# A change to a kernel

A Trainium2 kernel in raw Bass. Each change is traced through the code before it is run; then its result is given, and at the end why.

## The inputs

From the reference program:

~~~python
kernel_name = 'mk_adaln_ffn_d1_seqx_r4_c2a1fe'
_drawn_inputs = setup_inputs
def setup_inputs(seed: int=0):
    np.random.seed(seed)
    _w = jnp.asarray
    def _rec_inputs():
        import jax
        import jax.numpy as jnp
        _rk = jax.random.key(seed)
        x = -0.000125 + 0.9999 * jax.random.normal(jax.random.fold_in(_rk, 1), (8, 256, 1024), jnp.float32)
        _lenS = 256 - jax.random.randint(jax.random.fold_in(_rk, 7), (8,), 0, max(1, 256 // 4) + 1, jnp.int32)
        _lenS2 = 256 - jax.random.randint(jax.random.fold_in(_rk, 8), (8,), 0, max(1, 256 // 4) + 1, jnp.int32)
        itok_B_0_7 = jax.random.randint(jax.random.fold_in(_rk, 11), (8,), 0, 8, jnp.int32)
        return (x, itok_B_0_7)
    x, itok_B_0_7 = _rec_inputs()
    def _L0_cond_setup():
        import jax, jax.numpy as jnp
        import numpy as np
        TOP_K = 2
        LANG_BIAS = 5.0
        SCALING = 32.0 / 16.0
        LANGUAGE_PAD_ID = -1
        key = jax.random.key(seed)
        ks = jax.random.split(key, 6)
        B, T, D, O, E, R = (4, 512, 1024, 1024, 8, 16)
        x = jax.random.normal(ks[0], (B, T, D), dtype=jnp.float32)
        language_ids = jax.random.randint(ks[1], (B,), 0, E).astype(jnp.int64)
        W = jax.random.normal(ks[2], (O, D), dtype=jnp.float32) * (1.0 / np.sqrt(D))
        Wr = jax.random.normal(ks[3], (E, D), dtype=jnp.float32) * (1.0 / np.sqrt(D))
        A = jax.random.normal(ks[4], (E, R, D), dtype=jnp.float32) * (1.0 / np.sqrt(D))
        Bm = jax.random.normal(ks[5], (O, R), dtype=jnp.float32) * 0.0
        Bm = jnp.broadcast_to(Bm, (E, O, R)) + jax.random.normal(ks[5], (E, O, R), dtype=jnp.float32) * 0.02
        return {'x': x, 'language_ids': language_ids, 'W': W, 'Wr': Wr, 'A': A, 'B': Bm}
    _L0_cond_all = _L0_cond_setup()
    _L0_cond_in = {k: v for k, v in _L0_cond_all.items() if k in ('W', 'Wr', 'A', 'B')}
    del _L0_cond_all
    def _L0_ffn_setup():
        import jax, jax.numpy as jnp
        import numpy as np
        HD, M = (1024, 3584)
        key = jax.random.key(seed)
        k_x, k_g, k_u, k_d = jax.random.split(key, 4)
        scale = 1.0 / np.sqrt(HD)
        x = jax.random.normal(k_x, (4, 512, HD), dtype=jnp.float16)
        W_gate = jax.random.normal(k_g, (M, HD), dtype=jnp.float16) * jnp.float16(scale)
        W_up = jax.random.normal(k_u, (M, HD), dtype=jnp.float16) * jnp.float16(scale)
        W_down = jax.random.normal(k_d, (HD, M), dtype=jnp.float16) * jnp.float16(1.0 / np.sqrt(M))
        return {'x': x, 'W_gate': W_gate, 'W_up': W_up, 'W_down': W_down}
    _L0_ffn_all = _L0_ffn_setup()
    _L0_ffn_in = {k: v for k, v in _L0_ffn_all.items() if k in ('W_gate', 'W_up', 'W_down')}
    del _L0_ffn_all
    return {'x': x, 'itok_B_0_7': itok_B_0_7, 'L0_cond_W': _L0_cond_in['W'], 'L0_cond_Wr': _L0_cond_in['Wr'], 'L0_cond_A': _L0_cond_in['A'], 'L0_cond_B': _L0_cond_in['B'], 'L0_ffn_W_gate': _L0_ffn_in['W_gate'], 'L0_ffn_W_up': _L0_ffn_in['W_up'], 'L0_ffn_W_down': _L0_ffn_in['W_down']}
def setup_inputs(seed=0):
    import zlib
    import numpy as np
    out = dict(_drawn_inputs(seed))
    spreads = {}
    factors = {'L0_cond_Wr': 4.671}
    for name, (base, spread) in spreads.items():
        noise = np.random.default_rng([zlib.crc32(name.encode()), seed]).standard_normal(out[name].shape)
        drawn = base * np.exp(spread * noise) if base else spread * noise
        out[name] = jnp.asarray(drawn.astype(out[name].dtype))
    for name, factor in factors.items():
        out[name] = (out[name] * factor).astype(out[name].dtype)
    return out
~~~

## The kernel

This version passes the check below. Lines that stand in the diff are not repeated here, as marked.

~~~python
from contextlib import ExitStack
import concourse.bass as bass
from concourse import mybir
P = 128
BANK = 512
T = 512
TT = T // P
ALU = mybir.AluOpType
ACT = mybir.ActivationFunctionType
AX = mybir.AxisListType
F32 = mybir.dt.float32
F16 = mybir.dt.float16
I32 = mybir.dt.int32
U32 = mybir.dt.uint32
ABSMAX = bass.bass_isa.ReduceOp.absmax
LANG_BIAS = 5.0
LORA_SCALING = 2.0
EXP_ONE = 1 << 23
EXP_MASK = 0x7F800000
EXP_BIAS = 127
# ... lines 21 to 26 stand in the diff
WMAX_SLOTS = 3
WORK = 3
XR = 2
OUT = 3
def adaln_ffn(nc, xT, ids, W, WrT, AT, BT, Wg, Wu, Wd, outT):
    NB, _, KC, _ = xT.shape
    OC = W.shape[0]
    MC = Wg.shape[0]
    NBATCH = ids.shape[1]
    ER = AT.shape[2]
    E = WrT.shape[2]
    R = ER // E
    TILES = NB * TT
    PER_BATCH = TILES // NBATCH
    RC = ER + E
    K = KC * P
    K_LOG = K.bit_length() - 1
# ... lines 44 to 57 stand in the diff
        def sem(name):
            return ctx.enter_context(nc.semaphore(name))
        gu_banks = ctx.enter_context(nc.psum_tensor("gu_banks", [P, 4, BANK], F32))
        mix_banks = ctx.enter_context(nc.psum_tensor("mix_banks", [P, 4, BANK], F32))
        x_sb = sb("x_sb", [P, 2, KC, T], F32)
        w_sb = sb("w_sb", [P, OC, KC, P], F32)
        ar_sb = sb("ar_sb", [P, KC, RC], F32)
        bt_sb = sb("bt_sb", [ER, OC * P], F32)
        gu_ring = sb("gu_ring", [P, GU_SLOTS, 2, KC, P], F16)
        down_ring = sb("down_ring", [P, DOWN_SLOTS, MC, P], F16)
        y_hi = sb("y_hi", [P, KC, T], F16)
        y_lo = sb("y_lo", [P, KC, T], F16)
        h_hi = sb("h_hi", [P, MC, T], F16)
        h_lo = sb("h_lo", [P, MC, T], F16)
        work = sb("work", [P, WORK, T], F32)
        y_max = sb("y_max", [P, T], F32)
        y_s = sb("y_s", [P, T], F32)
        y_inv = sb("y_inv", [P, T], F32)
        out_inv = sb("out_inv", [P, 2, T], F32)
        xr = sb("xr", [P, XR, T], F32)
# ... lines 78 to 83 stand in the diff
        ids_f = sb("ids_f", [P, NBATCH], F32)
        bias = sb("bias", [P, TILES, E], F32)
        logit = sb("logit", [P, TT, E], F32)
        top = sb("top", [P, TT, 8], F32)
        top_at = sb("top_at", [P, TT, 8], U32)
        at_f = sb("at_f", [P, TT, 2], F32)
        diff = sb("diff", [P, TT], F32)
        ex = sb("ex", [P, TT], F32)
        den = sb("den", [P, TT], F32)
        wts = sb("wts", [P, TT, 2], F32)
        gate = sb("gate", [P, 2, TT, E], F32)
        wmax_part = sb("wmax_part", [P, MC], F32)
        wmax = sb("wmax", [P, 4], F32)
        y_raw = gu_ring[:].rearrange("p s g k j -> p (s g k j)").bitcast(F32).rearrange(
            "p (k t) -> p k t", k=KC)
# ... lines 99 to 107 stand in the diff
        d_xr = [sem(f"d_xr{i}") for i in range(XR)]
        d_out = [sem(f"d_out{i}") for i in range(OUT)]
        s_zero, s_ident, s_experts, s_bias = sem("s_zero"), sem("s_ident"), sem("s_experts"), sem("s_bias")
        s_route = sem("s_route")
        s_diff = sem("s_diff")
        s_exp = sem("s_exp")
        s_hg = sem("s_hg")
        s_tr = sem("s_tr")
# ... lines 116 to 121 stand in the diff
        s_ysc = sem("s_ysc")
        s_ylo = sem("s_ylo")
        s_scale = sem("s_scale")
        s_wred = sem("s_wred")
        s_wown = sem("s_wown")
        s_wall = sem("s_wall")
        s_g, s_u = sem("s_g"), sem("s_u")
        s_gs = sem("s_gs")
        s_silu = sem("s_silu")
        s_prod = sem("s_prod")
        s_h = sem("s_h")
        s_hi = sem("s_hi")
        s_rest = sem("s_rest")
        s_lo = sem("s_lo")
        s_d = sem("s_d")
        s_dlo = sem("s_dlo")
        s_dsum = sem("s_dsum")
        s_dun = sem("s_dun")
        s_out = sem("s_out")
        s_chain = sem("s_chain")
        def mix_plan():
            freed = [None] * 4
            at = 0
            plan = {}
            def take(key, n, done):
                nonlocal at
                banks = [(at + i) % 4 for i in range(n)]
                plan[key] = (banks, [freed[k] for k in banks if freed[k]])
# ... lines 150 to 179 stand in the diff
                    sp.wait_ge(s_wred, i - WMAX_SLOTS + 1)
                at = (i % WMAX_SLOTS) * wmax_chunk
                half = wmax_chunk // 2
                for side, src in enumerate((Wg, Wu)):
                    dst = down_flat[:, at + side * half:at + (side + 1) * half]
                    sp.dma_start(dst, src[i].rearrange("p k j -> p (k j)")).then_inc(
                        d_wmax[i % WMAX_SLOTS], 16)
            def load_gu(b, m):
                n = MC * b + m
                slot = n % GU_SLOTS
                if m < GU_SLOTS:
                    sp.wait_ge(s_ylo, KC * b + 2 * slot + 2)
                else:
                    sp.wait_ge(s_u, n - GU_SLOTS + 1)
                for side, src in enumerate((Wg, Wu)):
                    sp.dma_start(gu_ring[:, slot, side], src[m]).then_inc(d_gu[slot], 16)
            def load_down(b, o):
                d = OC * b + o
                if d < DOWN_SLOTS:
                    sp.wait_ge(s_wred, MC)
                else:
                    sp.wait_ge(s_d, d - DOWN_SLOTS + 1)
                sp.dma_start(down_ring[:, d % DOWN_SLOTS], Wd[o]).then_inc(d_down[d % DOWN_SLOTS], 16)
            def load_xr(d):
                if d >= XR:
                    sp.wait_ge(s_out, d - XR + 1)
                sp.dma_start(xr[:, d % XR], xT[d // OC, :, d % OC]).then_inc(d_xr[d % XR], 16)
            def store(d):
# ... lines 208 to 230 stand in the diff
                load_xr(OC * b + 1)
                for o in range(OC):
                    d = OC * b + o
                    if o + 2 < OC:
                        load_down(b, o + 2)
# ... lines 236 to 241 stand in the diff
        def _(pe):
            def take_mix(key):
                banks, frees = mix[key]
                for s, v in frees:
# ... lines 246 to 265 stand in the diff
                (k0,) = take_mix(("turn", b))
# ... lines 267 to 292 stand in the diff
                        bank = 2 * side + n % 2
                        for k in range(KC):
                            if m == 0 and side == 0:
                                pe.wait_ge(s_ylo, KC * b + k + 1)
                            for i, part in enumerate((y_hi, y_lo)):
                                mm = nc.tensor.matmul(gu_banks[:, bank, :], gu_ring[:, slot, side, k, :],
                                                      part[:, k, :], start=(k == 0 and i == 0),
                                                      stop=(k == KC - 1 and i == 1))
                        mm.then_inc(done, 1)
            def down(b):
                for o in range(OC):
                    d = OC * b + o
                    slot = d % DOWN_SLOTS
                    pe.wait_ge(d_down[slot], 16 * (d // DOWN_SLOTS + 1))
                    bhi, blo = take_mix(("down", d))
                    for m in range(MC):
                        if o == 0:
                            pe.wait_ge(s_lo, MC * b + m + 1)
                        for bank, part in ((bhi, h_hi), (blo, h_lo)):
# ... lines 312 to 319 stand in the diff
            def step(ins):
                count[0] += 1
                ins.then_inc(s_chain, 1)
                dve.wait_ge(s_chain, count[0])
            V = nc.vector
            def wide(ap, n):
                return ap.unsqueeze(2).broadcast_to([P, ap.shape[1], n])
            def setup():
                dve.wait_ge(d_ids, 16)
                step(V.tensor_copy(ids_f[:], ids_sb[:]))
                dve.wait_ge(s_experts, E)
                out4 = bias[:].rearrange("p (b t) e -> p b t e", b=NBATCH)
                for t in range(PER_BATCH):
                    step(V.tensor_tensor(out4[:, :, t, :],
                                         experts[:].unsqueeze(1).broadcast_to([P, NBATCH, E]),
# ... lines 335 to 341 stand in the diff
                    step(V.max(top[:, t, :], logit[:, t, :]))
                for t in range(TT):
                    step(V.max_index(top_at[:, t, :], top[:, t, :], logit[:, t, :]))
                V.tensor_tensor(diff[:], top[:, :, 1], top[:, :, 0], ALU.subtract).then_inc(s_diff, 1)
                step(V.tensor_copy(at_f[:], top_at[:, :, 0:2]))
                iota = experts[:].unsqueeze(1).broadcast_to([P, TT, E])
                for i in range(2):
                    step(V.tensor_tensor(gate[:, i], iota, wide(at_f[:, :, i], E), ALU.is_equal))
                dve.wait_ge(s_exp, b + 1)
                step(V.tensor_scalar(den[:], ex[:], 1.0, None, ALU.add))
                step(V.reciprocal(den[:], den[:]))
                step(V.tensor_scalar(wts[:, :, 0], den[:], LORA_SCALING, None, ALU.mult))
                step(V.tensor_tensor(wts[:, :, 1], wts[:, :, 0], ex[:], ALU.mult))
                for i in range(2):
                    step(V.tensor_tensor(gate[:, i], gate[:, i], wide(wts[:, :, i], E), ALU.mult))
                step(V.tensor_tensor(gate[:, 0], gate[:, 0], gate[:, 1], ALU.add))
                if b:
                    dve.wait_ge(s_tr, b)
                for t in range(TT):
                    ins = V.tensor_tensor(hg[:, t, :].rearrange("p (e r) -> p e r", e=E),
                                          banks[:, t, 0:ER].rearrange("p (e r) -> p e r", e=E),
                                          wide(gate[:, 0, t, :], R), ALU.mult)
                ins.then_inc(s_hg, 1)
            def reduce_weights(i):
                dve.wait_ge(d_wmax[i % WMAX_SLOTS], 32 * (i // WMAX_SLOTS + 1))
                at = (i % WMAX_SLOTS) * wmax_chunk
                V.tensor_reduce(wmax_part[:, i:i + 1], down_flat[:, at:at + wmax_chunk], AX.X, ALU.max,
                                apply_absolute_value=True).then_inc(s_wred, 1)
# ... lines 370 to 397 stand in the diff
                    V.tensor_tensor(y_raw[:, k, :], y_raw[:, k, :], y_s[:], ALU.mult).then_inc(s_ysc, 1)
                def rest_chunk(k):
                    dve.wait_ge(s_yhi, KC * b + k + 1)
                    V.tensor_tensor(y_lo[:, k, :], y_raw[:, k, :], y_hi[:, k, :],
                                    ALU.subtract).then_inc(s_ylo, 1)
                scale_chunk(0)
                for k in range(KC):
                    if k + 1 < KC:
# ... lines 406 to 413 stand in the diff
                    step(V.tensor_scalar(wmax[:, 1:2], wmax[:, 1:2], WMAX_FLOOR, None, ALU.max))
                    wbits = wmax[:].bitcast(I32)
                    step(V.tensor_scalar(wbits[:, 1:2], wbits[:, 1:2], EXP_MASK, None, ALU.bitwise_and))
                    step(V.tensor_scalar(wbits[:, 2:3], wbits[:, 1:2], -2.0,
                                         float((3 * EXP_BIAS + C_LOG) * EXP_ONE), ALU.mult, ALU.add))
# ... lines 419 to 430 stand in the diff
                    tile = work[:, n % WORK, :]
                    dve.wait_ge(s_g, n + 1)
# ... lines 433 to 443 stand in the diff
                    tile = o_sb[:, d % OUT, :]
# ... lines 445 to 471 stand in the diff
            def gateup(b):
                if b:
                    act.wait_ge(s_d, OC * b)
                for m in range(MC):
                    n = MC * b + m
                    tile = work[:, n % WORK, :]
                    act.wait_ge(s_gs, n + 1)
                    S.activation(tile, tile, ACT.Silu).then_inc(s_silu, 1)
                    act.wait_ge(s_h, n + 1)
# ... lines 481 to 487 stand in the diff
                    if d >= OUT:
# ... lines 489 to 496 stand in the diff
            G.memset(ident[:], 0.0).then_inc(s_zero, 1)
            pool.wait_ge(s_zero, 1)
            G.affine_select(out=ident[:], in_=ident[:], compare_op=ALU.not_equal, fill=1.0, base=0,
# ... lines 500 to 506 stand in the diff
                    pool.wait_ge(s_wown, 1)
                    G.partition_all_reduce(wmax[:, 1:2], wmax[:, 0:1], P, ABSMAX).then_inc(s_wall, 1)
            def gateup(b):
                pool.wait_ge(s_scale, b + 1)
                for m in range(MC):
                    n = MC * b + m
# ... lines 513 to 518 stand in the diff
                    tile = o_sb[:, d % OUT, :]
                    pool.wait_ge(s_dsum, d + 1)
                    G.tensor_tensor(tile, tile, out_inv[:, b % 2, :], ALU.mult).then_inc(s_dun, 1)
# ... lines 522 to 530 stand in the diff
    import concourse.bacc as bacc
    from concourse.bass_utils import run_bass_kernel_spmd
    x, W, Wr, A, B = (np.asarray(a) for a in (x, L0_cond_W, L0_cond_Wr, L0_cond_A, L0_cond_B))
    Wg, Wu, Wd = (np.asarray(a) for a in (L0_ffn_W_gate, L0_ffn_W_up, L0_ffn_W_down))
    D = x.shape[-1]
    NB, KC = x.shape[0] * x.shape[1] // T, D // P
    E, R, _ = A.shape
    def stationary(w):
        o, i = w.shape
        return w.reshape(o // P, P, i // P, P).transpose(0, 3, 2, 1)
    arrays = {
        "xT": x.reshape(NB, T, KC, P).transpose(0, 3, 2, 1),
        "ids": np.asarray(itok_B_0_7).reshape(1, -1),
        "W": stationary(W),
        "WrT": Wr.reshape(E, KC, P).transpose(2, 1, 0),
        "AT": A.reshape(E * R, KC, P).transpose(2, 1, 0),
        "BT": B.transpose(0, 2, 1).reshape(E * R, -1),
        "Wg": stationary(Wg),
        "Wu": stationary(Wu),
        "Wd": stationary(Wd),
    }
    arrays = {k: np.ascontiguousarray(v) for k, v in arrays.items()}
    nc = bacc.Bacc("TRN2", target_bir_lowering=False, num_devices=1)
    args = [nc.dram_tensor(k, v.shape, mybir.dt.from_np(v.dtype), kind="ExternalInput").ap()
            for k, v in arrays.items()]
    args.append(nc.dram_tensor("outT", (NB, P, KC, T), F32, kind="ExternalOutput").ap())
    adaln_ffn(nc, *args)
    r = run_bass_kernel_spmd(nc, [arrays], core_ids=[0])
    got = r.results[0]["outT"]
    return got.transpose(0, 3, 2, 1).reshape(x.shape)
~~~

## The check

Each version is built for the chip and then run in the instruction-level simulator with its race detector on. The run must end, and the outputs must be finite and agree with the reference within bounds. A version can fail by a data race, a semaphore race, a deadlock, NaN or inf, wrong values, a read of memory that it has not written, or a refusal by the build. The simulator fills memory that was never written with NaN and refuses most reads of bytes that still belong to an earlier tile.

## Change 1, to the kernel above

~~~diff
--- before.py
+++ after.py
@@ -21,6 +21,8 @@
 Y_TOP = 14
 LO_SHIFT = 2.0 ** 11
 Y_FLOOR = 2.0 ** -60
+YS_FLOOR = 2.0 ** -20
+XW_FLOOR = 2.0 ** -30
 WMAX_FLOOR = 2.0 ** -14
 GU_SLOTS = 4
 DOWN_SLOTS = 2
@@ -44,14 +46,48 @@
     assert K == 1 << K_LOG and ER == P and OC == KC
     assert KC * T * 4 == GU_SLOTS * 2 * KC * P * 2
     C_LOG = Y_TOP + 1 - 2 * (K_LOG + Y_TOP + 2)
-    PHASES = [("route", 0), ("base", 0), ("route", 1)]
-    for b in range(NB):
-        PHASES.append(("gateup", b))
+    NATIVE = OC // 2
+    MID = OC // 2
+    PHASES = [("route", 0), ("base", 0, 0, MID), ("route", 1), ("base", 0, MID, OC), ("settle", 0),
+              ("base", 1, 0, NATIVE), ("gateup", 0)]
+    for b in range(1, NB):
+        start = NATIVE if b == 1 else 0
+        mid = (start + OC) // 2
         if b + 1 < NB:
-            PHASES.append(("base", b + 1))
-        if b + 2 < NB:
-            PHASES.append(("route", b + 2))
-        PHASES.append(("down", b))
+            PHASES += [("base", b, start, mid), ("route", b + 1), ("base", b, mid, OC)]
+        else:
+            PHASES += [("base", b, start, OC)]
+        PHASES += [("settle", b), ("down", b - 1), ("gateup", b)]
+    PHASES += [("down", NB - 1)]
+    def in_f32(b, o):
+        return b == 0 or (b == 1 and o < NATIVE)
+    def split_chunks(b, o):
+        return OC * (b - 1) - NATIVE + o + 1
+    W_UNITS = OC * KC * P // T
+    U_PER_O = KC * P // T
+    K_PER_U = KC // U_PER_O
+    O_ORDER = [(NATIVE + i) % OC for i in range(OC)]
+    def units(b):
+        w = [("W", (o, j)) for o in O_ORDER for j in range(U_PER_O)] if b == 1 else []
+        return [("x", k) for k in range(KC)] + w
+    def units_before(b):
+        return sum(len(units(i)) for i in range(1, b))
+    def slots(b):
+        per = 2 if b == 1 else 1
+        maxima = ([("w_max", o) for o in range(OC)] if b == 1 else []) + [("x_max", i) for i in range(KC // 2)]
+        plan = {m: [a] for m, a in enumerate(maxima)}
+        at = len(maxima)
+        plan[at] = [("own", None)]
+        plan[at + 1] = [("all", None)]
+        plan[at + 2] = [("scale", None)]
+        us = units(b)
+        for i in range(0, len(us), per):
+            plan[at + 3 + i // per] = [("unit", units_before(b) + i + j) for j in range(per)]
+        assert max(plan) <= MC - 2
+        return plan
+    def unit_list():
+        return [u for b in range(1, NB) for u in [(b,) + u for u in units(b)]]
+    UNITS = unit_list()
     with ExitStack() as ctx:
         def sb(name, shape, dt):
             return ctx.enter_context(nc.sbuf_tensor(name, shape, dt))
@@ -78,6 +114,8 @@
         o_sb = sb("o_sb", [P, OUT, T], F32)
         hg = sb("hg", [P, TT, ER], F32)
         hgT = sb("hgT", [ER, T], F32)
+        xw_part = sb("xw_part", [P, OC + KC // 2], F32)
+        xw = sb("xw", [P, 5, 2], F32)
         ident = sb("ident", [P, P], F32)
         experts = sb("experts", [P, E], F32)
         ids_sb = sb("ids_sb", [P, NBATCH], I32)
@@ -99,9 +137,11 @@
         down_flat = down_ring[:].rearrange("p s m j -> p (s m j)")
         wmax_chunk = 2 * KC * P
         assert WMAX_SLOTS * wmax_chunk <= DOWN_SLOTS * MC * P
+        d_x0 = [sem(f"d_x0_{i}") for i in range(KC // 2)]
         d_x = [sem(f"d_x{i}") for i in range(2)]
         d_w = [sem(f"d_w{i}") for i in range(OC)]
-        d_ar, d_bt, d_ids = sem("d_ar"), sem("d_bt"), sem("d_ids")
+        d_ar = [sem(f"d_ar{i}") for i in range(2)]
+        d_bt, d_ids = sem("d_bt"), sem("d_ids")
         d_wmax = [sem(f"d_wmax{i}") for i in range(WMAX_SLOTS)]
         d_gu = [sem(f"d_gu{i}") for i in range(GU_SLOTS)]
         d_down = [sem(f"d_down{i}") for i in range(DOWN_SLOTS)]
@@ -116,6 +156,16 @@
         s_hgT = sem("s_hgT")
         s_y = sem("s_y")
         s_yraw = sem("s_yraw")
+        s_ysum = sem("s_ysum")
+        s_xwpart = sem("s_xwpart")
+        s_own = sem("s_own")
+        s_all = sem("s_all")
+        s_xw = sem("s_xw")
+        s_cmul = sem("s_cmul")
+        s_chi = sem("s_chi")
+        s_crest = sem("s_crest")
+        s_clo = sem("s_clo")
+        s_rescale = sem("s_rescale")
         s_ymax = sem("s_ymax")
         s_yall = sem("s_yall")
         s_yhi = sem("s_yhi")
@@ -150,30 +200,45 @@
                 for k in banks:
                     freed[k] = done
                 at = (at + n) % 4
-            for phase, b in PHASES:
-                if phase == "route" and b == 1:
-                    at = 0
-                    take(("route", b), 4, (s_hg, b + 1))
+            for phase, b, *span in PHASES:
                 if phase == "base":
-                    take(("turn", b), 1, (s_hgT, b + 1))
-                    for o in range(OC):
-                        take(("base", OC * b + o), 1, (s_yraw, OC * b + o + 1))
+                    if span[0] == 0 and b:
+                        take(("turn", b), 1, (s_hgT, b + 1))
+                    for o in range(*span):
+                        if in_f32(b, o):
+                            take(("base", b, o), 1, (s_yraw, OC * b + o + 1))
+                        else:
+                            take(("base", b, o), 2, (s_ysum, split_chunks(b, o)))
+                        if b == 0 and o == 0:
+                            take(("turn", b), 1, (s_hgT, b + 1))
                 if phase == "down":
-                    at += at % 2
-                    at %= 4
                     for o in range(OC):
                         take(("down", OC * b + o), 2, (s_dsum, OC * b + o + 1))
             return plan
         mix = mix_plan()
-        def route_banks(b):
-            return mix_banks if b == 1 else gu_banks
+        def x_part(b, k, part):
+            return x_sb[:, b % 2, k, :].bitcast(F16)[:, part * T:(part + 1) * T]
+        def w_unit(o, j):
+            return w_sb[:, o, j * K_PER_U:(j + 1) * K_PER_U, :].rearrange("p k j -> p (k j)")
+        def w_part(o, k, part):
+            at = part * T + (k % K_PER_U) * P
+            return w_unit(o, k // K_PER_U).bitcast(F16)[:, at:at + P]
+        def unit(c):
+            b, what, where = UNITS[c]
+            if what == "x":
+                return x_sb[:, b % 2, where, :], x_part(b, where, 0), x_part(b, where, 1), xw[:, 2, 0:1]
+            whole = w_unit(*where)
+            half = whole.bitcast(F16)
+            return whole, half[:, 0:T], half[:, T:2 * T], xw[:, 2, 1:2]
+        plans = {b: slots(b) for b in range(1, NB)}
+        def beside(b, m, action):
+            return [arg for name, arg in plans.get(b + 1, {}).get(m, []) if name == action]
         block = ctx.enter_context(nc.Block())
         @block.sync
         def _(sp):
             def load_x(b):
                 if b >= 2:
                     sp.wait_ge(s_y, OC * (b - 1))
-                    sp.wait_ge(s_route, b - 1)
                 sp.dma_start(x_sb[:, b % 2], xT[b]).then_inc(d_x[b % 2], 16)
             def load_wmax(i):
                 if i >= WMAX_SLOTS:
@@ -208,23 +273,30 @@
                 sp.wait_ge(s_out, d + 1)
                 sp.dma_start(outT[d // OC, :, d % OC], o_sb[:, d % OUT]).then_inc(d_out[d % OUT], 16)
             sp.dma_start(ids_sb[:], ids.broadcast_to([P, NBATCH])).then_inc(d_ids, 16)
-            sp.dma_start(ar_sb[:, :, 0:ER], AT).then_inc(d_ar, 16)
-            sp.dma_start(ar_sb[:, :, ER:RC], WrT).then_inc(d_ar, 16)
-            load_x(0)
+            for i in range(KC // 2):
+                if i < 2:
+                    ks = slice(0, 2) if i == 0 else slice(2, KC)
+                    sp.dma_start(ar_sb[:, ks, 0:ER], AT[:, ks]).then_inc(d_ar[i], 16)
+                    sp.dma_start(ar_sb[:, ks, ER:RC], WrT[:, ks]).then_inc(d_ar[i], 16)
+                ks = slice(2 * i, 2 * i + 2)
+                sp.dma_start(x_sb[:, 0, ks], xT[0, :, ks]).then_inc(d_x0[i], 16)
             for o in range(OC):
                 sp.dma_start(w_sb[:, o], W[o]).then_inc(d_w[o], 16)
                 if o == 0:
                     sp.dma_start(bt_sb[:], BT).then_inc(d_bt, 16)
-                if o < WMAX_SLOTS:
-                    load_wmax(o)
-            load_x(1)
-            for i in range(WMAX_SLOTS, MC):
+                if o == 3:
+                    load_x(1)
+            for i in range(MC):
                 load_wmax(i)
+            for m in range(GU_SLOTS):
+                load_gu(0, m)
             for b in range(NB):
-                for m in range(MC):
+                for m in range(GU_SLOTS, MC):
+                    if m == 2 * GU_SLOTS and 1 <= b and b + 1 < NB and b + 1 > 2:
+                        load_x(b + 1)
+                    if m == 2 * GU_SLOTS and b == 0:
+                        load_x(2)
                     load_gu(b, m)
-                if b + 2 < NB:
-                    load_x(b + 2)
                 load_down(b, 0)
                 load_down(b, 1)
                 load_xr(OC * b)
@@ -236,6 +308,9 @@
                     store(d)
                     if o + 2 < OC:
                         load_xr(d + 2)
+                    if o == 3 and b + 1 < NB:
+                        for m in range(GU_SLOTS):
+                            load_gu(b + 1, m)
             for i in range(OUT):
                 sp.wait_ge(d_out[i], 16 * len(range(i, OC * NB, OUT)))
         @block.tensor
@@ -246,20 +321,22 @@
                     pe.wait_ge(s, v)
                 return banks
             def route(b):
-                if b == 0:
-                    pe.wait_ge(d_ar, 32)
-                pe.wait_ge(d_x[b % 2], 16 * (b // 2 + 1))
-                banks = route_banks(b)
-                if b == 1:
-                    take_mix(("route", 1))
-                elif b >= 2:
+                if b >= 2:
                     pe.wait_ge(s_prod, MC * (b - 1))
-                for t in range(TT):
-                    for k in range(KC):
-                        mm = nc.tensor.matmul(banks[:, t, 0:RC], x_sb[:, b % 2, k, t * P:(t + 1) * P],
+                if b:
+                    pe.wait_ge(s_hg, b)
+                    pe.wait_ge(d_x[b % 2], 16 * ((b + b % 2) // 2))
+                for k in range(KC):
+                    if b == 0:
+                        if k in (0, 2):
+                            pe.wait_ge(d_ar[k // 2], 32)
+                        if k % 2 == 0:
+                            pe.wait_ge(d_x0[k // 2], 16)
+                    for t in range(TT):
+                        mm = nc.tensor.matmul(gu_banks[:, t, 0:RC], x_sb[:, b % 2, k, t * P:(t + 1) * P],
                                               ar_sb[:, k, :], start=(k == 0), stop=(k == KC - 1))
                 mm.then_inc(s_route, 1)
-            def base(b):
+            def turn(b):
                 pe.wait_ge(s_hg, b + 1)
                 if b == 0:
                     pe.wait_ge(s_ident, 1)
@@ -267,26 +344,49 @@
                 for t in range(TT):
                     mm = nc.tensor.transpose(mix_banks[:, k0, t * P:(t + 1) * P], hg[:, t, :], ident[:])
                 mm.then_inc(s_tr, 1)
-                for o in range(OC):
-                    if b == 0:
-                        pe.wait_ge(d_w[o], 16)
-                    (bk,) = take_mix(("base", OC * b + o))
-                    for k in range(KC):
-                        nc.tensor.matmul(mix_banks[:, bk, :], w_sb[:, o, k, :], x_sb[:, b % 2, k, :],
-                                         start=(k == 0), stop=False)
+            def base(b, first, end):
+                if first == 0 and b:
+                    turn(b)
+                def lora(o):
                     if o == 0:
                         pe.wait_ge(s_hgT, b + 1)
                         if b == 0:
                             pe.wait_ge(d_bt, 16)
-                    nc.tensor.matmul(mix_banks[:, bk, :], bt_sb[:, o * P:(o + 1) * P], hgT[:],
-                                     start=False, stop=True).then_inc(s_y, 1)
+                    nc.tensor.matmul(mix_banks[:, mix[("base", b, o)][0][0], :], bt_sb[:, o * P:(o + 1) * P],
+                                     hgT[:], start=False, stop=True,
+                                     skip_group_check=True).then_inc(s_y, 1)
+                for o in range(first, end):
+                    if b == 0:
+                        pe.wait_ge(d_w[o], 16)
+                    banks = take_mix(("base", b, o))
+                    if in_f32(b, o):
+                        for k in range(KC):
+                            nc.tensor.matmul(mix_banks[:, banks[0], :], w_sb[:, o, k, :], x_sb[:, b % 2, k, :],
+                                             start=(k == 0), stop=False, skip_group_check=True)
+                    else:
+                        if o == first:
+                            pe.wait_ge(s_clo, units_before(b + 1))
+                            if b == 1:
+                                pe.wait_ge(s_rescale, 1)
+                        for k in range(KC):
+                            for bank, wp, xp in ((0, 0, 0), (1, 0, 1), (1, 1, 0)):
+                                nc.tensor.matmul(mix_banks[:, banks[bank], :], w_part(o, k, wp), x_part(b, k, xp),
+                                                 start=(k == 0 and wp == 0),
+                                                 stop=(bank == 1 and k == KC - 1 and wp == 1),
+                                                 skip_group_check=True)
+                    if b == 0 and o == 0:
+                        turn(0)
+                    else:
+                        if b == 0 and o == 1:
+                            lora(0)
+                        lora(o)
             def gateup(b):
                 for m in range(MC):
                     n = MC * b + m
                     slot = n % GU_SLOTS
                     pe.wait_ge(d_gu[slot], 32 * (n // GU_SLOTS + 1))
-                    if m < 2:
-                        pe.wait_ge(s_hg, min(b + 2, NB) if b else 1)
+                    if m == 0:
+                        pe.wait_ge(s_hg, min(b + 2, NB))
                     for side, (done, freed) in enumerate(((s_g, s_gs), (s_u, s_prod))):
                         if n >= 2:
                             pe.wait_ge(freed, n - 1)
@@ -312,8 +412,9 @@
                             mm = nc.tensor.matmul(mix_banks[:, bank, :], down_ring[:, slot, m, :],
                                                   part[:, m, :], start=(m == 0), stop=(m == MC - 1))
                     mm.then_inc(s_d, 1)
-            for phase, b in PHASES:
-                {"route": route, "base": base, "gateup": gateup, "down": down}[phase](b)
+            for phase, b, *span in PHASES:
+                if phase != "settle":
+                    {"route": route, "base": base, "gateup": gateup, "down": down}[phase](b, *span)
         @block.vector
         def _(dve):
             count = [0]
@@ -335,7 +436,7 @@
                                          wide(ids_f[:], E), ALU.is_equal))
                 step(V.tensor_scalar(bias[:], bias[:], LANG_BIAS, None, ALU.mult))
             def route(b):
-                banks = route_banks(b)
+                banks = gu_banks
                 dve.wait_ge(s_route, b + 1)
                 step(V.tensor_tensor(logit[:], banks[:, :, ER:RC], bias[:, TT * b:TT * (b + 1), :], ALU.add))
                 for t in range(TT):
@@ -370,28 +471,43 @@
             def token_max(out, k0, k1):
                 step(V.tensor_reduce(out[:], y_raw[:, k0:k1, :].rearrange("p k t -> p t k"), AX.X,
                                      ALU.max, apply_absolute_value=True))
-            def base(b):
-                reduced = 0
-                for o in range(OC):
+            def base(b, first, end):
+                for o in range(first, end):
                     if b == 0:
                         for _ in range(3):
-                            reduce_weights(reduced)
-                            reduced += 1
+                            reduce_weights(reduced[0])
+                            reduced[0] += 1
+                    if not in_f32(b, o):
+                        dve.wait_ge(s_yraw, OC * b + o + 1)
+                        V.tensor_tensor(y_raw[:, o, :], mix_banks[:, mix[("base", b, o)][0][0], :],
+                                        y_raw[:, o, :], ALU.add).then_inc(s_ysum, 1)
                     if o == OC - 3:
+                        if b:
+                            dve.wait_ge(s_ysum, split_chunks(b, o))
                         dve.wait_ge(s_yraw, OC * b + OC - 2)
                         token_max(y_max, 0, OC - 2)
+            def settle(b):
+                if b:
+                    dve.wait_ge(s_ysum, split_chunks(b, OC - 1))
                 dve.wait_ge(s_yraw, OC * (b + 1))
                 token_max(y_inv, OC - 2, OC)
                 V.tensor_tensor(y_max[:], y_max[:], y_inv[:], ALU.max).then_inc(s_ymax, 1)
+                if b == 0:
+                    while reduced[0] < MC:
+                        reduce_weights(reduced[0])
+                        reduced[0] += 1
                 dve.wait_ge(s_yall, b + 1)
-                step(V.tensor_scalar(y_max[:], y_max[:], Y_FLOOR, None, ALU.max))
+                step(V.tensor_scalar(y_max[:], y_max[:], YS_FLOOR if b else Y_FLOOR, None, ALU.max))
                 bits = y_max[:].bitcast(I32)
                 step(V.tensor_scalar(bits, bits, EXP_MASK, None, ALU.bitwise_and))
                 if b:
                     dve.wait_ge(s_h, MC * b)
                 step(V.tensor_scalar(y_s[:].bitcast(I32), bits, -1.0,
                                      float((2 * EXP_BIAS + Y_TOP) * EXP_ONE), ALU.mult, ALU.add))
-                step(V.tensor_scalar(y_inv[:], y_max[:], 2.0 ** -Y_TOP, None, ALU.mult))
+                if b:
+                    step(V.tensor_scalar(y_inv[:], y_max[:], 2.0 ** -Y_TOP, xw[:, 4, 1:2], ALU.mult, ALU.mult))
+                else:
+                    step(V.tensor_scalar(y_inv[:], y_max[:], 2.0 ** -Y_TOP, None, ALU.mult))
                 if b:
                     dve.wait_ge(s_u, MC * b)
                 def scale_chunk(k):
@@ -406,8 +522,6 @@
                         scale_chunk(k + 1)
                     rest_chunk(k)
                 if b == 0:
-                    for i in range(reduced, MC):
-                        reduce_weights(i)
                     dve.wait_ge(s_wred, MC)
                     V.tensor_reduce(wmax[:, 0:1], wmax_part[:], AX.X, ALU.max).then_inc(s_wown, 1)
                     dve.wait_ge(s_wall, 1)
@@ -419,12 +533,32 @@
                     step(V.tensor_scalar(wbits[:, 3:4], wbits[:, 1:2], 2.0,
                                          float((-EXP_BIAS - C_LOG) * EXP_ONE), ALU.mult, ALU.add))
                 dve.wait_ge(s_ysc, KC * (b + 1))
-                step(V.tensor_scalar(y_s[:], y_s[:], wmax[:, 2:3], None, ALU.mult))
+                if b:
+                    step(V.tensor_scalar(y_s[:], y_s[:], xw[:, 4, 0:1], wmax[:, 2:3], ALU.mult, ALU.mult))
+                else:
+                    step(V.tensor_scalar(y_s[:], y_s[:], wmax[:, 2:3], None, ALU.mult))
                 if b >= 2:
                     dve.wait_ge(s_dun, OC * (b - 1))
                 V.scalar_tensor_tensor(out=out_inv[:, b % 2, :], in0=y_inv[:], scalar=wmax[:, 3:4],
                                        in1=y_inv[:], op0=ALU.mult, op1=ALU.mult).then_inc(s_scale, 1)
                 dve.wait_ge(s_scale, b + 1)
+            def piece_max(out_col, piece):
+                V.tensor_reduce(xw_part[:, out_col:out_col + 1], piece, AX.X, ALU.max,
+                                apply_absolute_value=True).then_inc(s_xwpart, 1)
+                parts[0] += 1
+            def scales(b):
+                dve.wait_ge(s_all, b)
+                step(V.tensor_scalar(xw[:, 1], xw[:, 1], XW_FLOOR, None, ALU.max))
+                bits = xw[:].bitcast(I32)
+                step(V.tensor_scalar(bits[:, 1], bits[:, 1], EXP_MASK, None, ALU.bitwise_and))
+                step(V.tensor_scalar(bits[:, 2], bits[:, 1], -1.0,
+                                     float((2 * EXP_BIAS + Y_TOP) * EXP_ONE), ALU.mult, ALU.add))
+                step(V.tensor_scalar(xw[:, 3], xw[:, 1], 2.0 ** -Y_TOP, None, ALU.mult))
+                V.tensor_tensor(xw[:, 4], xw[:, 2:4, 0], xw[:, 2:4, 1], ALU.mult).then_inc(s_xw, 1)
+                dve.wait_ge(s_xw, b)
+                if b == 1:
+                    dve.wait_ge(s_y, OC + NATIVE)
+                    V.tensor_scalar(hgT[:], hgT[:], xw[:, 4, 0:1], None, ALU.mult).then_inc(s_rescale, 1)
             def gateup(b):
                 for m in range(MC):
                     n = MC * b + m
@@ -433,11 +567,28 @@
                     if n >= WORK:
                         dve.wait_ge(s_lo, n - WORK + 1)
                     V.tensor_tensor(tile, gu_banks[:, n % 2, :], y_inv[:], ALU.mult).then_inc(s_gs, 1)
+                    for c in beside(b, m - 1, "unit"):
+                        dve.wait_ge(s_chi, c + 1)
+                        V.tensor_tensor(o_sb[:, c % OUT, :], o_sb[:, c % OUT, :], unit(c)[1],
+                                        ALU.subtract).then_inc(s_crest, 1)
                     dve.wait_ge(s_u, n + 1)
                     dve.wait_ge(s_silu, n + 1)
                     V.tensor_tensor(tile, gu_banks[:, 2 + n % 2, :], tile, ALU.mult).then_inc(s_prod, 1)
                     dve.wait_ge(s_hi, n + 1)
                     V.tensor_tensor(tile, tile, h_hi[:, m, :], ALU.subtract).then_inc(s_rest, 1)
+                    nb = b + 1
+                    for o in beside(b, m, "w_max"):
+                        piece_max(o, w_sb[:, o].rearrange("p k j -> p (k j)"))
+                    for i in beside(b, m, "x_max"):
+                        if i == 0:
+                            dve.wait_ge(d_x[nb % 2], 16 * ((nb + nb % 2) // 2))
+                        piece_max(OC + i, x_sb[:, nb % 2, 2 * i:2 * i + 2, :].rearrange("p k t -> p (k t)"))
+                    for _ in beside(b, m, "own"):
+                        dve.wait_ge(s_xwpart, parts[0])
+                        step(V.tensor_reduce(xw[:, 0, 0:1], xw_part[:, OC:], AX.X, ALU.max))
+                        V.tensor_reduce(xw[:, 0, 1:2], xw_part[:, 0:OC], AX.X, ALU.max).then_inc(s_own, 1)
+                    for _ in beside(b, m, "scale"):
+                        scales(nb)
             def down(b):
                 for o in range(OC):
                     d = OC * b + o
@@ -445,27 +596,55 @@
                     dve.wait_ge(s_dlo, d + 1)
                     V.tensor_tensor(tile, mix_banks[:, mix[("down", d)][0][0], :], tile,
                                     ALU.add).then_inc(s_dsum, 1)
+            reduced = [0]
+            parts = [0]
             setup()
-            order = list(PHASES)
-            for phase, b in order:
-                {"route": route, "base": base, "gateup": gateup, "down": down}[phase](b)
+            for phase, b, *span in PHASES:
+                {"route": route, "base": base, "settle": settle, "gateup": gateup,
+                 "down": down}[phase](b, *span)
         @block.scalar
         def _(act):
             S = nc.scalar
             def route(b):
                 act.wait_ge(s_diff, b + 1)
                 S.activation(ex[:], diff[:], ACT.Exp).then_inc(s_exp, 1)
-            def base(b):
+            def turn(b):
                 act.wait_ge(s_tr, b + 1)
                 if b:
                     act.wait_ge(s_y, OC * b)
-                S.copy(hgT[:], mix_banks[:, mix[("turn", b)][0][0], :]).then_inc(s_hgT, 1)
-                if b:
+                bank = mix_banks[:, mix[("turn", b)][0][0], :]
+                if b >= 2:
+                    act.wait_ge(s_xw, b)
+                    S.mul(hgT[:], bank, xw[:, 4, 0:1]).then_inc(s_hgT, 1)
+                else:
+                    S.copy(hgT[:], bank).then_inc(s_hgT, 1)
+            def copy_chunk(b, o):
+                y = OC * b + o
+                banks = mix[("base", b, o)][0]
+                act.wait_ge(s_y, y + 1)
+                if not in_f32(b, o):
+                    ins = S.mul(y_raw[:, o, :], mix_banks[:, banks[1], :], 1.0 / LO_SHIFT)
+                elif b:
+                    ins = S.mul(y_raw[:, o, :], mix_banks[:, banks[0], :], xw[:, 4, 0:1])
+                else:
+                    ins = S.copy(y_raw[:, o, :], mix_banks[:, banks[0], :])
+                ins.then_inc(s_yraw, 1)
+            def base(b, first, end):
+                if first == 0 and b != 1:
+                    turn(b)
+                if b == 1 and first == 0:
+                    return
+                if b and first == (NATIVE if b == 1 else 0):
                     act.wait_ge(s_u, MC * b)
-                for o in range(OC):
-                    y = OC * b + o
-                    act.wait_ge(s_y, y + 1)
-                    S.copy(y_raw[:, o, :], mix_banks[:, mix[("base", y)][0][0], :]).then_inc(s_yraw, 1)
+                    if b == 1:
+                        act.wait_ge(s_xw, 1)
+                        for o in range(NATIVE):
+                            copy_chunk(b, o)
+                for o in range(first, end):
+                    copy_chunk(b, o)
+            def settle(b):
+                if b == 0:
+                    turn(1)
                 for k in range(KC):
                     act.wait_ge(s_ysc, KC * b + k + 1)
                     S.copy(y_hi[:, k, :], y_raw[:, k, :]).then_inc(s_yhi, 1)
@@ -481,7 +660,15 @@
                     S.copy(h_hi[:, m, :], tile).then_inc(s_hi, 1)
                     act.wait_ge(s_rest, n + 1)
                     S.mul(h_lo[:, m, :], tile, LO_SHIFT).then_inc(s_lo, 1)
+                    for c in beside(b, m, "unit"):
+                        if c == units_before(b + 1):
+                            act.wait_ge(s_route, b + 2)
+                            if b == 0:
+                                act.wait_ge(s_y, OC + NATIVE)
+                        act.wait_ge(s_cmul, c + 1)
+                        S.copy(unit(c)[1], o_sb[:, c % OUT, :]).then_inc(s_chi, 1)
             def down(b):
+                act.wait_ge(s_clo, units_before(min(b + 2, NB)))
                 for o in range(OC):
                     d = OC * b + o
                     act.wait_ge(s_d, d + 1)
@@ -489,8 +676,9 @@
                         act.wait_ge(d_out[d % OUT], 16 * (d // OUT))
                     S.mul(o_sb[:, d % OUT, :], mix_banks[:, mix[("down", d)][0][1], :],
                           1.0 / LO_SHIFT).then_inc(s_dlo, 1)
-            for phase, b in PHASES:
-                {"route": route, "base": base, "gateup": gateup, "down": down}[phase](b)
+            for phase, b, *span in PHASES:
+                {"route": route, "base": base, "settle": settle, "gateup": gateup,
+                 "down": down}[phase](b, *span)
         @block.gpsimd
         def _(pool):
             G = nc.gpsimd
@@ -500,7 +688,7 @@
                             pattern=[[-1, P]], channel_multiplier=1).then_inc(s_ident, 1)
             for e in range(E):
                 G.memset(experts[:, e:e + 1], float(e)).then_inc(s_experts, 1)
-            def base(b):
+            def settle(b):
                 pool.wait_ge(s_ymax, b + 1)
                 G.partition_all_reduce(y_max[:], y_max[:], P, ABSMAX).then_inc(s_yall, 1)
                 if b == 0:
@@ -513,6 +701,24 @@
                     tile = work[:, n % WORK, :]
                     pool.wait_ge(s_prod, n + 1)
                     G.tensor_tensor(tile, tile, y_s[:], ALU.mult).then_inc(s_h, 1)
+                    for _ in beside(b, m, "all"):
+                        pool.wait_ge(s_own, b + 1)
+                        G.partition_all_reduce(xw[:, 1], xw[:, 0], P, ABSMAX).then_inc(s_all, 1)
+                    for c in beside(b, m - 1, "unit"):
+                        pool.wait_ge(s_crest, c + 1)
+                        G.tensor_scalar(unit(c)[2], o_sb[:, c % OUT, :], LO_SHIFT, 1.0, ALU.mult,
+                                        ALU.mult).then_inc(s_clo, 1)
+                    for c in beside(b, m, "unit"):
+                        place, _, _, scale = unit(c)
+                        if c == units_before(b + 1):
+                            pool.wait_ge(s_xw, b + 1)
+                            for i in range(OUT):
+                                if b:
+                                    pool.wait_ge(d_out[i], 16 * len(range(i, OC * b, OUT)))
+                        if c >= units_before(b + 1) + OUT:
+                            pool.wait_ge(s_clo, c - OUT + 1)
+                        G.tensor_scalar(o_sb[:, c % OUT, :], place, scale, 1.0, ALU.mult,
+                                        ALU.mult).then_inc(s_cmul, 1)
             def down(b):
                 for o in range(OC):
                     d = OC * b + o
@@ -522,9 +728,9 @@
                     pool.wait_ge(s_dun, d + 1)
                     pool.wait_ge(d_xr[d % XR], 16 * (d // XR + 1))
                     G.tensor_tensor(tile, tile, xr[:, d % XR, :], ALU.add).then_inc(s_out, 1)
-            for phase, b in PHASES:
-                if phase != "route":
-                    {"base": base, "gateup": gateup, "down": down}[phase](b)
+            for phase, b, *span in PHASES:
+                if phase not in ("route", "base"):
+                    {"settle": settle, "gateup": gateup, "down": down}[phase](b)
 def kernel(x, itok_B_0_7, L0_cond_W, L0_cond_Wr, L0_cond_A, L0_cond_B, L0_ffn_W_gate, L0_ffn_W_up,
            L0_ffn_W_down):
     import numpy as np
~~~

### Trace

1. The diff by hunk.
   - Constants: `YS_FLOOR`, `XW_FLOOR`.
   - `PHASES` is rebuilt with base spans and `settle`; `slots`/`units` schedule the conversions.
   - New buffers `xw_part` and `xw`.
   - New semaphores: `d_x0`, two `d_ar`, `s_ysum`, `s_xwpart`, `s_own`, `s_all`, `s_xw`, `s_cmul`, `s_chi`, `s_crest`, `s_clo`, `s_rescale`.
   - Bank plan: split base chunks take two banks, and every route uses `gu_banks`.
   - SP: x0 in pieces, `load_x` loses its `s_route` wait, and calls to `load_x` and `load_gu` move.
   - PE: route is k-outer, with `turn`, `lora` and split matmuls.
   - DVE, ACT, Pool: `settle`, `scales`, piece maxima, and in-place fp16 splits of `x_sb` and `w_sb` through `o_sb`.

2. Sizes: NB = 2048/512 = 4, OC = KC = 8, MC = 28, NATIVE = MID = 4. The phases run route0, base0[0,4), route1, base0[4,8), settle0, base1[0,4), gateup0; then base1[4,6), route2, base1[6,8), settle1, down0, gateup1; then base2[0,4), route3, base2[4,8), settle2, down1, gateup2; then base3, settle3, down2, gateup3, down3. Every engine walks this list.

3. Slot plan. For b=1 there are 8 w_max and 4 x_max slots (0..11), own 12, all 13, scale 14, and 8+16 = 24 units two at a time in slots 15..26. The maximum is 26 = MC-2, so the assert holds. For b=2: x_max 0..3, own 4, all 5, scale 6, units 7..14.

4. Mix banks. Base0 o=0 takes bank 0, turn0 bank 1, and o=1..7 banks 2,3,0,1,2,3,0. Turn1 takes bank 1, and base1 native takes 2,3,0,1, the last after `s_hgT` 2. Do four parked results survive gateup0? Gateup writes only `gu_banks`; the next taker, base1 o=4 (banks 2,3), waits for `s_yraw` 9 and 10. The parked banks are kept. Each accumulation has its own start matmul, and the deferred `lora(0)` adds to bank 0, which o=3 takes only after `s_yraw` 1.

5. Route on `gu_banks`. Route1 waits for `s_hg` 1, after DVE's reads for route0; gateup0 waits for `s_hg` 2. Route2 waits for `s_prod` 28, by which DVE has read both sides of every gateup0 bank. No overlap remains there.

6. In-place conversion. Can ACT overwrite x1 or W that PE still reads in fp32? The first unit waits `act.wait_ge(s_route, b + 2)` = 2 and `act.wait_ge(s_y, OC + NATIVE)` = 12, covering route1 and the native base matmuls. Pool reads the unit before `s_cmul`, and writes the low half only after `s_crest`. For `o_sb`, unit c waits for `s_clo` c-2, meaning unit c-3 is done. At slot i the odd unit 2i+1 needs unit 2i-2, which Pool finishes earlier in the same m. This ring closes without a cycle.

7. `xw` and `hgT`. `own` fills both columns of `xw[:, 0]` before `s_own`; `scales` waits for `s_all`. The `hgT` rescale waits for `s_y` 12, and PE's split chunks wait for `s_rescale`. ACT's turn2 rewrites `hgT` only after `s_y` 16. Every new read has a writer before it.

8. `y_raw` and `gu_ring` share bytes. Base1 copies wait for `s_u` 28, after gateup0's last read of the ring. The prefetch inside down0 waits for `s_ylo` 10, 12, 14, 16, two chunks of 2048 bytes per 4096-byte slot. This matches.

9. Loads of x. `load_x(1)` is issued at startup and raises `d_x[1]` to 16. Batch 0 uses `d_x0`. The SP loop holds `if m == 2 * GU_SLOTS and 1 <= b and b + 1 < NB and b + 1 > 2: load_x(b + 1)` and `if m == 2 * GU_SLOTS and b == 0: load_x(2)`. For b=0: x2 at m=8. For b=1: b+1 = 2 is not above 2, so nothing. For b=2: x3 at m=8. For b=3: nothing.

10. Is x2 in time for route2? At b=0 SP passes `load_gu(0,4..7)` with `s_u` 1..4, then `load_x(2)` waits for `s_y` 8, reached in base0. PE's route2 comes after gateup0, so those counts arrive and `d_x[0]` reaches 16 = 16*((2+0)//2). The dropped `s_route` wait is covered: route0 precedes base0 on PE, and the Trainium skill states that matmuls complete in program order.

11. Is x3 in time for route3? PE waits `pe.wait_ge(d_x[b % 2], 16 * ((b + b % 2) // 2))` = `d_x[1]` >= 32. Only `load_x(1)` has raised it, to 16; the other 16 come from `load_x(3)` in SP's b=2 loop at m=8. Before that, SP must pass `load_gu(2, 4)`: n = 60, `sp.wait_ge(s_u, n - GU_SLOTS + 1)` = 57.

12. Who raises `s_u` to 57? Gateup0 and gateup1 give 56. The 57th increment is gateup2 m=0 on PE, which stands after route3, base2[4,8), settle2 and down1. PE stops in route3 for x3, while SP stops at `s_u` 57 before issuing x3. Could another SP line supply x3? The down loop issues only `load_down`, `load_xr`, stores and `load_gu(b + 1, m)` for m 0..3, and the printed listing and hunks together cover the whole SP loop.

13. In fact SP may stop earlier. Its b=1 down section belongs to PE's down1, also after route3. `load_gu(1, 27)` needs `s_u` 52, which is met; `load_down(1,0)` has d=8 and needs `s_d` 7, met by down0; `load_down(1,1)` needs 8, met. With o=0, `load_down(1,2)` needs `s_d` 9, raised only by down1 o=0, after route3. So the block is met sooner, inside SP's b=1 iteration; step 12's wait lies further along the same cycle. Either way SP cannot reach `load_x(3)`.

14. Weighing. The cycle route3 → `d_x[1]` 32 → SP's down1 loads and `load_gu(2,4)` → down1/gateup2 → route3 is independent of timing. The conversions, bank plan and aliases before it showed no unordered access, and no refused operand was seen. The forecast is a hang in batch 2's base phase, with PE, SP and the engines behind them waiting.

Verdict before the run: it deadlocks (chance of passing: 3 in 100).

### Result

The version deadlocked.

~~~text
DeadlockException: Deadlock detected!
simulate(): machine quiescent with 68 timeline(s) still parked — deadlock:
  core 0 I-10403: parked on SemWait { wait: SyncWait { sync_type: semaphore, id: 154, ant_name: Some("s_ymax"), wait_mode: sem_ge_imm, wait_value: Some(3), wait_reg: None }, receive_overhead_ns: 35 }
  core 0 I-3639: parked on SemWait { wait: SyncWait { sync_type: semaphore, id: 105, ant_name: Some("d_x1"), wait_mode: sem_ge_imm, wait_value: Some(32), wait_reg: None }, receive_overhead_ns: 29 }
[cut]
~~~

## Trying a fix

Steps 11 to 13 found it: the PE wait for `d_x1` at 32 is route3's wait for `load_x(3)`, and Pool's `s_ymax` 3 is settle2 behind it. The repair must issue x3 in SP's `b` = 1 ring loop, ahead of down1's loads.

~~~diff
--- before.py
+++ after.py
@@ -293,8 +293,6 @@
             for b in range(NB):
                 for m in range(GU_SLOTS, MC):
-                    if m == 2 * GU_SLOTS and 1 <= b and b + 1 < NB and b + 1 > 2:
-                        load_x(b + 1)
-                    if m == 2 * GU_SLOTS and b == 0:
-                        load_x(2)
+                    if m == 2 * GU_SLOTS and b + 2 < NB:
+                        load_x(b + 2)
                     load_gu(b, m)
                 load_down(b, 0)
~~~

SP now issues x2 at `b` = 0 and x3 at `b` = 1. The latter needs `s_u` 32 from gateup1 and `s_y` 16 from base1, both before route3, and the last reads of x1 are behind `s_y` 16. `d_x[1]` reaches 32. The risk is a race or wrong value in batches 2 and 3, which the hang hid; their bank, `xw` and `o_sb` orders trace cleanly, so passing is likely. Chance of passing: 83 in 100.

The patched version passed the check.

The run confirms that x3 issued in SP's `b` = 1 trip ends the hang; the patched version was not run on a chip. The patch cures the fault, since it breaks the cycle itself, adds no wait and gives up no part of the change. The try's "must issue x3 in SP's `b` = 1 ring loop" is too strict: after that loop and before `load_down(1, 0)`, where the starting kernel has its `load_x(b + 2)`, x3 would also stand ahead of the wait for `s_d` 9 (not run). The pass, with both guards merged, also shows that the hang hid no second fault that the check catches.

## Why change 1 failed

The rule comes from the code: a load must not stand in its queue behind a wait that is met only by work after the load's own consumer. The starting kernel kept it: trip `b` issued `load_x(b + 2)` before its down loads, and `route(b + 2)` stood after `gateup(b)`. A chip would hang too (not run), since the same semaphore cycle is in the program.

The trace in hindsight. The trace's forecast of a hang in batch 2's base phase was right, by the right cause. Steps 11 and 13 decided it, and both hold.

Step 12 is false in "SP stops at `s_u` 57": SP stops earlier, at `s_d` 9 in its b=1 trip, as step 13 recounts. Step 2 is false in "Every engine walks this list": SP loops over `b` itself, and Pool skips the route and base phases.

The patched version's pass supports steps 4 to 8 in the simulator only.

To carry over. When a change reorders phases and moves a prefetch, list for each load the trip that issues it and the phase that waits for it, and check that the issuing queue's earlier waits do not need work after that phase.
